# A change to a kernel

A Trainium2 kernel in raw Bass. Each change is traced through the code before it is run; then its result is given, and at the end why.

## The inputs

The reference program's inputs, by name, type and shape:

~~~text
dense_ctx: float32 [512, 16]
ids: int32 [512, 50]
tbl_0: float32 [1250, 300]
tbl_1: float32 [12500, 300]
tbl_2: float32 [1250, 300]
tbl_3: float32 [1250, 300]
tbl_4: float32 [1000, 300]
tbl_5: float32 [1000, 300]
tbl_6: float32 [1250, 300]
tbl_7: float32 [12500, 300]
tbl_8: float32 [12500, 300]
tbl_9: float32 [1250, 300]
tbl_10: float32 [1000, 300]
tbl_11: float32 [1250, 300]
tbl_12: float32 [12500, 300]
tbl_13: float32 [1000, 300]
tbl_14: float32 [1250, 300]
tbl_15: float32 [1250, 300]
tbl_16: float32 [1250, 300]
tbl_17: float32 [1250, 300]
tbl_18: float32 [1250, 300]
tbl_19: float32 [12500, 300]
tbl_20: float32 [1000, 300]
tbl_21: float32 [1000, 300]
tbl_22: float32 [1250, 300]
tbl_23: float32 [1250, 300]
tbl_24: float32 [1000, 300]
tbl_25: float32 [1000, 300]
tbl_26: float32 [1250, 300]
tbl_27: float32 [12500, 300]
tbl_28: float32 [1250, 300]
tbl_29: float32 [1000, 300]
tbl_30: float32 [1000, 300]
tbl_31: float32 [1000, 300]
tbl_32: float32 [1000, 300]
tbl_33: float32 [1000, 300]
tbl_34: float32 [1250, 300]
tbl_35: float32 [1000, 300]
tbl_36: float32 [1000, 300]
tbl_37: float32 [1250, 300]
tbl_38: float32 [1000, 300]
tbl_39: float32 [1250, 300]
tbl_40: float32 [1000, 300]
tbl_41: float32 [1000, 300]
tbl_42: float32 [1000, 300]
tbl_43: float32 [1250, 300]
tbl_44: float32 [1250, 300]
tbl_45: float32 [1250, 300]
tbl_46: float32 [1000, 300]
tbl_47: float32 [1000, 300]
tbl_48: float32 [1000, 300]
tbl_49: float32 [1000, 300]
r_label_embedding: float32 [512, 200, 300]
W_top1: float32 [216, 512]
b_top1: float32 [512]
W_top2: float32 [512, 256]
b_top2: float32 [256]
W_top3: float32 [256, 1]
L0_rec_w1: float32 [300, 8]
L0_rec_b1: float32 [8]
L0_rec_w2: float32 [8, 1]
L0_rec_w3: float32 [300, 8]
L0_rec_b3: float32 [8]
L0_rec_w4: float32 [8, 1]
L0_rec_w5: float32 [600, 300]
L0_rec_b5: float32 [300]
L0_rec_w6: float32 [300, 300]
L0_rec_b6: float32 [300]
L0_rec_w7: float32 [44850, 300]
L0_rec_b7: float32 [300]
L0_rec_w8: float32 [600, 300]
L0_rec_b8: float32 [300]
L0_rec_v: float32 [300, 4]
~~~

## The kernel

This version passes the check below. Lines that stand in the diff are not repeated here, as marked.

~~~python
from contextlib import ExitStack
import numpy as np
import concourse.bass as bass
from concourse import mybir
F32 = mybir.dt.float32
F32R = mybir.dt.float32r
I32 = mybir.dt.int32
ALU = mybir.AluOpType
ACT = mybir.ActivationFunctionType
AX = mybir.AxisListType
P = 128
B, F, E, K = 512, 50, 300, 200
T = 8
C = 4
BT = B // P
EC, ECH = 3, E // 3
CTX, H1, H2 = 16, 512, 256
KZ = K // 2
# ... lines 19 to 46 stand in the diff
            return ctx.enter_context(nc.sbuf_tensor(name, shape, dt))
        def pb(name, shape):
            return ctx.enter_context(nc.psum_tensor(name, shape, F32))
        def sem(name):
            return ctx.enter_context(nc.semaphore(name))
        stream = sb("stream", [P, GR, GF * E])
        vi, vj = (stream[:, FG, n * ROUNDS * TR * C:(n + 1) * ROUNDS * TR * C]
                  .rearrange("p (n c) -> p n c", c=C) for n in range(2))
        raw = sb("raw", [P, 2, TH * E])
# ... lines 56 to 72 stand in the diff
        junk = flat[:, part(JR * E)].rearrange("p (r e) -> p r e", r=JR)
        w5 = flat[0:ECH, part(2 * EC * E)].rearrange("p (c e) -> p c e", c=2 * EC)
        w6 = flat[0:ECH, part(EC * E)].rearrange("p (c e) -> p c e", c=EC)
        taken[0] = 0
        wt1 = flat[0:KZ, part(2 * H1)].rearrange("p (c n) -> p c n", c=2)
        wt1c = flat[0:CTX, part(H1)]
        ctxT = flat[0:CTX, part(B)]
        wt2 = flat[:, part(4 * H2)].rearrange("p (c n) -> p c n", c=4)
        wt3, bt1, bt2 = flat[:, part(2)], flat[:, part(4)], flat[:, part(2)]
        f7s = flat[:, part(E)]
        f7T = flat[0:ECH, part(EC * P)].rearrange("p (c b) -> p c b", c=EC)
        zT = flat[0:KZ, part(2 * P)].rearrange("p (c b) -> p c b", c=2)
# ... lines 85 to 101 stand in the diff
        pr = sb("pr", [P, 2, 2, F])
        absum = sb("absum", [P, F])
        padded = sb("padded", [P, F], I32)
        padrow = sb("padrow", [P, F])
        nmax = sb("nmax", [P, 2])
        psum_ = sb("psum_", [P, 2])
# ... lines 108 to 114 stand in the diff
        s_v = sem("v_loaded")
        s_wa = sem("w5_w6_w8_loaded")
        s_top = sem("top_weights_loaded")
        s_gat = [sem(f"gathered_{n}") for n in range(GR)]
        s_raw = [sem(f"w7_loaded_{s}") for s in range(2)]
        s_wh = sem("w7_high_ready")
        s_wl = sem("w7_low_ready")
        s_lab = [sem(f"labels_loaded_{s}") for s in range(LR)]
        s_ident = sem("ident_ready")
        s_wsp = sem("score_weights_summed")
        s_wsc = sem("score_weights_ready")
        s_g = sem("g_ready")
        s_gp = sem("g_product_ready")
        s_jf = sem("junk_free")
        s_ajf = sem("act_junk_free")
        s_df = sem("diag_free")
        s_sc = sem("scores_ready")
        s_e1 = sem("score_exp_ready")
        s_ab = sem("abs_ready")
        s_ms = sem("mask_steps")
        s_mx = sem("max_ready")
        s_p = sem("softmax_exp_ready")
        s_rd = sem("rden_ready")
        s_d = [sem("diag1_ready"), sem("diag2_ready")]
# ... lines 139 to 149 stand in the diff
        s_o8t = sem("o8_taken")
        s_lu = sem("labels_used")
        s_z = sem("z_ready")
        s_zt = sem("z_taken")
# ... lines 154 to 168 stand in the diff
            sp.dma_start(wsw, a["w13"]).then_inc(s_pre, 16)
            sp.dma_start(vi, a["vi"]).then_inc(s_v, 16)
            sp.dma_start(vj, a["vj"]).then_inc(s_v, 16)
            sp.dma_start(w5, a["w5"].rearrange("(c p) e -> p c e", p=ECH)).then_inc(s_wa, 16)
            sp.dma_start(w6, a["w6"].rearrange("(c p) e -> p c e", p=ECH)).then_inc(s_wa, 16)
            sp.dma_start(w8[:, :, :], a["w8"].rearrange("(c p) e -> p c e", p=ECH)).then_inc(s_wa, 16)
# ... lines 175 to 191 stand in the diff
            sp.dma_start(wt2, a["wt2"].rearrange("(c p) n -> p c n", p=P)).then_inc(s_top, 16)
            sp.dma_start(wt3, a["wt3"]).then_inc(s_top, 16)
            sp.dma_start(bt1, a["bt1"]).then_inc(s_top, 16)
            sp.dma_start(bt2, a["bt2"]).then_inc(s_top, 16)
            with sp.Fori(1, CHUNKS // LR) as r:
                for s in range(LR):
                    sp.wait_ge(s_lu, LR * (r - 1) + s + 1)
                    sp.dma_start(stream[:, s, :], a["lab"][bass.ds(LR * r + s, 1), :, :].rearrange("c p n -> (c p) n"))\
                      .then_inc(s_lab[s], 16)
# ... lines 201 to 207 stand in the diff
            pool.wait_ge(s_ident, 2)
            pool.affine_select(out=ident[:, :], in_=ident[:, :], compare_op=ALU.not_equal, fill=1.0, base=0,
                               pattern=[[-1, P]], channel_multiplier=1).then_inc(s_ident, 1)
            pool.wait_ge(s_ids, 16)
            for t in range(BT):
                for f in range(F):
                    slot, _ = group(t, f // GF)
                    if f % GF == 0:
                        n = FG * t + f // GF
                        if n == FG:
                            pool.wait_ge(s_g, 1)
                        if n >= GR:
                            pool.wait_ge(s_df, GF * (n - GR + 1) + DR)
                    at = f % GF * E
                    pool.indirect_dma_start(stream[:, slot, at:at + E], None, a[f"tbl_{f}"],
                                            bass.IndirectOffsetOnAxis(ids[:, t, f:f + 1], 0)).then_inc(s_gat[slot], 16)
            with pool.Fori(0, ROUNDS) as r:
                for s in range(2):
# ... lines 226 to 232 stand in the diff
            dve.tensor_tensor(vi, vi, vj, ALU.mult).then_inc(s_gp, 1)
            dve.wait_ge(s_gp, 1)
            dve.tensor_reduce(g[:, :], vi, AX.X, ALU.add).then_inc(s_g, 1)
            dve.wait_ge(s_wsp, 1)
            for n in range(2):
                dve.tensor_copy(wsc[:, n, :], acc[:, n, 0:E + 1]).then_inc(s_wsc, 1)
            dve.wait_ge(s_wsc, 2)
            def score(t, grp, i, j):
                slot, _ = group(t, grp)
                f = DR * i + j
                for s in range(2):
                    dve.wait_ge(s_jf, scored(t) + 2 * (GF * grp + f) + s + 1)
                    dve.scalar_tensor_tensor(junk[:, s, :], stream[:, slot, bass.ds(f * E, E)], 1.0,
                                             wsc[:, s, 0:E], ALU.mult, ALU.mult,
                                             accum_out=sa[:, s, bass.ds(GF * grp + f, 1)]).then_inc(s_jf, 1)
            def softmax(t):
                dve.wait_ge(s_ab, t + 1)
                dve.tensor_scalar(padded[:, :], absum[:, :], 0.0, None, ALU.is_equal).then_inc(s_ms, 1)
                dve.wait_ge(s_ms, 4 * t + 1)
                dve.wait_ge(s_e1, 2 * (t + 1))
                for s in range(2):
                    dve.copy_predicated(es[:, s, :], padded[:, :], padrow[:, :]).then_inc(s_ms, 1)
                dve.wait_ge(s_ms, 4 * t + 3)
                dve.tensor_reduce(nmax[:, :], es[:, :, :], AX.X, ALU.max).then_inc(s_ms, 1)
                dve.wait_ge(s_ms, 4 * t + 4)
                dve.tensor_scalar(nmax[:, :], nmax[:, :], -1.0, None, ALU.mult).then_inc(s_mx, 1)
                dve.wait_ge(s_p, 2 * (t + 1))
                dve.reciprocal(rden[:, t % 2, :], psum_[:, :]).then_inc(s_rd, 1)
            for t in range(-1, BT):
                for grp in range(FG):
                    if t + 1 < BT:
                        slot, count = group(t + 1, grp)
                        dve.wait_ge(s_gat[slot], count)
                    if t < 0:
                        with dve.Fori(0, 2) as i:
                            for j in range(DR):
                                score(0, grp, i, j)
                        continue
                    if t == 0:
                        dve.wait_ge(s_ident, 3)
                    with dve.Fori(0, 2) as i:
                        for j in range(DR):
                            f = GF * grp + DR * i + j
                            dve.wait_ge(s_df, F * t + f + 1)
                            dve.tensor_scalar(diag[:, j, 0, :], ident[:, :], pr[:, t % 2, 0, bass.ds(f, 1)], None,
                                              ALU.mult).then_inc(s_d[0], 1)
                            if t + 1 < BT:
# ... lines 280 to 307 stand in the diff
                        t = 2 * h + c // LC
                        dve.wait_ge(s_o8, t + 1)
                        dve.wait_ge(s_zt, t + 1)
                        dve.tensor_tensor(o8[:, :], po8[:, 0:E], o6[:, bass.ds(t, 1), :].rearrange("p t e -> p (t e)"),
                                          ALU.add).then_inc(s_o8t, 1)
                        dve.wait_ge(s_o8t, t + 1)
                    dve.wait_ge(s_lab[c % LR], 16 * (2 * LC // LR * h + c // LR + 1))
                    for k in range(LK):
                        sl = stream[:, c % LR, k * E:(k + 1) * E]
                        col = c % LC * LK + k
# ... lines 318 to 324 stand in the diff
                slot, _ = group(t, grp)
                f = DR * i + j
                act.wait_ge(s_ajf, F * t + GF * grp + f + 1)
                act.activation(ajunk, stream[:, slot, bass.ds(f * E, E)], ACT.Abs,
                               accum_out=absum[:, bass.ds(GF * grp + f, 1)]).then_inc(s_ajf, 1)
            def softmax(t):
                act.wait_ge(s_ajf, F * (t + 1) + 1)
                act.nop().then_inc(s_ab, 1)
                act.wait_ge(s_jf, scored(t + 1) + JR)
                for s in range(2):
                    act.activation(es[:, s, :], sa[:, s, :], ACT.Exp, bias=wsc[:, s, E:E + 1]).then_inc(s_e1, 1)
                act.wait_ge(s_mx, t + 1)
                for s in range(2):
                    act.activation(pr[:, t % 2, s, :], es[:, s, :], ACT.Exp, bias=nmax[:, s:s + 1],
                                   accum_out=psum_[:, s:s + 1]).then_inc(s_p, 1)
                act.wait_ge(s_p, 2 * (t + 1))
            def chunks(ap):
                return ap.rearrange("p (c b) -> p c b", b=P)
            def tail(t, n):
                if n:
                    act.wait_ge(s_tp, (STEPS - 1) * t + n)
                if n == 0:
                    act.wait_ge(s_pool, t + 1)
                    act.wait_ge(s_rd, t + 1)
                    for s in range(2):
# ... lines 350 to 360 stand in the diff
                    ins = act.activation(f6s, xp[:, 1, 0:E], ACT.Copy)
                elif n == 5:
                    ins = act.activation(f6T, chunks(xp[0:ECH, 0, 0:EC * P]), ACT.Copy)
                elif n == 6:
                    ins = act.activation(o6[:, t, :], xp[:, 2, 0:E], ACT.Copy)
                ins.then_inc(s_te, 1)
            for t in range(-1, BT):
                if t >= 1:
                    tail(t - 1, 0)
                for grp in range(FG):
                    if t + 1 < BT:
                        slot, count = group(t + 1, grp)
                        act.wait_ge(s_gat[slot], count)
                        if t >= 0:
                            act.wait_ge(s_ms, 4 * (t + 1))
                    with act.Fori(0, 2) as i:
                        for j in range(DR):
                            f = GF * grp + DR * i + j
                            if t >= 0:
                                act.wait_ge(s_df, F * t + f + 1)
                                act.wait_ge(s_ident, 3)
                                act.activation(diag[:, j, 1, :], ident[:, :], ACT.Copy,
                                               scale=pr[:, t % 2, 1, bass.ds(f, 1)]).then_inc(s_d[1], 1)
                            if t + 1 < BT:
                                absum_of(t + 1, grp, i, j)
                    if t >= 1:
                        tail(t - 1, grp + 1)
                if t >= 1:
                    tail(t - 1, FG + 1)
                if t + 1 < BT:
                    softmax(t + 1)
            for n in range(STEPS):
# ... lines 393 to 428 stand in the diff
                act.activation(f7T, chunks(xp[0:ECH, 0, 0:EC * P]), ACT.Copy).then_inc(s_che, 1)
            def tower(t):
                act.wait_ge(s_ml, 4 * t + 1)
                act.activation(zT, chunks(xp[0:KZ, 0, 0:2 * P]), ACT.Copy).then_inc(s_mle, 1)
                act.wait_ge(s_top, 16 * 7)
                act.wait_ge(s_ml, 4 * t + 2)
                for m in range(4):
                    ins = act.activation(h1T[:, m, :], xp[:, 1, m * P:(m + 1) * P], ACT.Relu, bias=bt1[:, m:m + 1])
                ins.then_inc(s_mle, 1)
                act.wait_ge(s_ml, 4 * t + 3)
                for m in range(2):
                    ins = act.activation(h2T[:, m, :], xp[:, 2, m * P:(m + 1) * P], ACT.Relu, bias=bt2[:, m:m + 1])
                ins.then_inc(s_mle, 1)
                act.wait_ge(s_ml, 4 * t + 4)
                act.activation(y_sb[:, bass.ds(t * P, P)], xp[0:1, 0, 0:P], ACT.Copy).then_inc(s_mle, 1)
            act.wait_ge(s_cf, TR * (ROUNDS - 1) + TLAST + CR)
            chain(0)
            with act.Fori(0, BT - 1) as t:
                act.wait_ge(s_o8, t + 1)
# ... lines 448 to 454 stand in the diff
                ins = pe.matmul(acc[:, n, 0:E + 1], w12[:, n, :], wsw[:, n, :], start=True, stop=True)
            ins.then_inc(s_wsp, 1)
            pe.wait_ge(s_ident, 3)
            pe.wait_ge(s_wa, 16 * 7)
            pe.wait_ge(s_wsc, 2)
            pe.nop().then_inc(s_df, DR)
            pe.nop().then_inc(s_cf, CR)
            pe.nop().then_inc(s_ajf, 1)
            pe.nop().then_inc(s_zt, 1)
            def weighted(t, grp, i, j, start, stop):
                slot, _ = group(t, grp)
                f = DR * i + j
                for s in range(2):
                    pe.wait_ge(s_d[s], F * t + GF * grp + f + 1)
                    ins = pe.matmul(acc[:, 2 * (t % 2) + s, 0:E], diag[:, j, s, :], stream[:, slot, bass.ds(f * E, E)],
                                    start=start, stop=stop, skip_group_check=True)
                ins.then_inc(s_df, 1)
            def tail(t, n):
                pe.wait_ge(s_te, STEPS * t + n)
                if n == 1:
                    for s in range(2):
                        for c in range(EC):
# ... lines 477 to 483 stand in the diff
                    bank, row, left, right = {2: (2, 0, qT, w5), 4: (1, 1, hT, w6), 6: (2, 3, f6T, w8)}[n]
                    count = 2 * EC if n == 2 else EC
                    pe.matmul(xp[:, bank, 0:E], ones[:, :], brow[:, row, :], start=True, stop=False)
                    for c in range(count):
                        ins = pe.matmul(xp[:, bank, 0:E], left[:, c, :], right[:, c, :], start=False,
                                        stop=c == count - 1)
                ins.then_inc(s_tp, 1)
            for t in range(BT):
                for grp in range(FG):
                    slot, count = group(t, grp)
                    pe.wait_ge(s_gat[slot], count)
                    if grp in (0, FG - 1):
                        for f in range(GF):
                            weighted(t, grp, f // DR, f % DR, grp == 0 and f == 0, grp > 0 and f == GF - 1)
                    else:
                        with pe.Fori(0, 2) as i:
                            for j in range(DR):
                                weighted(t, grp, i, j, False, False)
                    if t >= 1:
                        tail(t - 1, grp + 1)
                pe.wait_ge(s_df, F * (t + 1) + DR)
                pe.nop().then_inc(s_pool, 1)
                if t >= 1:
                    tail(t - 1, STEPS - 1)
            for n in range(1, STEPS):
                tail(BT - 1, n)
# ... lines 510 to 543 stand in the diff
                    ins = pe.transpose(xp[0:ECH, 0, c * P:(c + 1) * P], f7s[:, c * ECH:(c + 1) * ECH], ident[:, :])
                ins.then_inc(s_ch, 1)
                pe.wait_ge(s_che, 2 * t + 2)
                if not isinstance(t, int):
                    pe.wait_ge(s_o8t, t)
                for c in range(EC):
                    ins = pe.matmul(po8[:, 0:E], f7T[:, c, :], w8[:, EC + c, :], start=c == 0, stop=c == EC - 1)
                ins.then_inc(s_o8, 1)
            def tower(t):
                pe.wait_ge(s_lu, LC * (t + 1))
                for c in range(2):
                    ins = pe.transpose(xp[0:KZ, 0, c * P:(c + 1) * P], z[:, c * KZ:(c + 1) * KZ], ident[:, :])
                ins.then_inc(s_ml, 1)
                pe.wait_ge(s_ml, 4 * t + 1)
                pe.nop().then_inc(s_zt, 1)
                pe.wait_ge(s_mle, 4 * t + 1)
                pe.wait_ge(s_top, 16 * 7)
                for m in range(4):
                    ms = slice(m * P, (m + 1) * P)
                    for c in range(2):
                        pe.matmul(xp[:, 1, ms], wt1[:, c, ms], zT[:, c, :], start=c == 0, stop=False)
                    ins = pe.matmul(xp[:, 1, ms], wt1c[:, ms], ctxT[:, bass.ds(t * P, P)], start=False, stop=True)
                ins.then_inc(s_ml, 1)
                pe.wait_ge(s_mle, 4 * t + 2)
                for m in range(2):
                    for c in range(4):
                        ins = pe.matmul(xp[:, 2, m * P:(m + 1) * P], wt2[:, c, m * P:(m + 1) * P], h1T[:, c, :],
                                        start=c == 0, stop=c == 3)
                ins.then_inc(s_ml, 1)
                pe.wait_ge(s_mle, 4 * t + 3)
                for c in range(2):
                    ins = pe.matmul(xp[0:1, 0, 0:P], wt3[:, c:c + 1], h2T[:, c, :], start=c == 0, stop=c == 1)
                ins.then_inc(s_ml, 1)
                pe.wait_ge(s_mle, 4 * t + 4)
            chain(0)
            with pe.Fori(0, BT - 1) as t:
                chain(t + 1)
                tower(t)
            tower(BT - 1)
def layout(inputs):
# ... lines 584 to 592 stand in the diff
    d["w7"] = w7[halves].reshape(ROUNDS, 2, P, TH * E)
# ... lines 594 to 600 stand in the diff
    d["w24"] = np.stack([np.repeat(f[f"L0_rec_w{n}"], P, 1) for n in (2, 4)], 1)
    for n in (5, 6, 8):
        d[f"w{n}"] = f[f"L0_rec_w{n}"]
    for n in (5, 6, 7, 8):
        d[f"b{n}"] = f[f"L0_rec_b{n}"]
    d["lab"] = f["r_label_embedding"].reshape(BT, P, LC, LK * E).transpose(0, 2, 1, 3).reshape(BT * LC, P, LK * E)
    d["wt1"], d["wt2"] = f["W_top1"], f["W_top2"]
    d["wt3"] = np.ascontiguousarray(f["W_top3"].reshape(2, P).T)
    d["bt1"] = np.ascontiguousarray(f["b_top1"].reshape(4, P).T)
    d["bt2"] = np.ascontiguousarray(f["b_top2"].reshape(2, P).T)
    d["ctxT"] = np.ascontiguousarray(f["dense_ctx"].T)
    return {k: np.ascontiguousarray(x) for k, x in d.items()}
def kernel(**inputs):
    import concourse.bacc as bacc
    from concourse.bass_utils import run_bass_kernel_spmd
    nc = bacc.Bacc("TRN2", target_bir_lowering=False, num_devices=1)
    arrays = layout({k: np.asarray(v) for k, v in inputs.items()})
    aps = {k: nc.dram_tensor(f"in_{k}", v.shape, mybir.dt.from_np(v.dtype), kind="ExternalInput").ap()
           for k, v in arrays.items()}
    out = nc.dram_tensor("out_y", (B, 1), F32, kind="ExternalOutput").ap()
    build(nc, aps, out)
    r = run_bass_kernel_spmd(nc, [{f"in_{k}": v for k, v in arrays.items()}], core_ids=[0])
    return r.results[0]["out_y"]
~~~

## The check

Each version is built for the chip and then run in the instruction-level simulator with its race detector on. The run must end, and the outputs must be finite and agree with the reference within bounds. A version can fail by a data race, a semaphore race, a deadlock, NaN or inf, wrong values, a read of memory that it has not written, or a refusal by the build. The simulator fills memory that was never written with NaN and refuses most reads of bytes that still belong to an earlier tile.

## Change 1, to the kernel above

~~~diff
--- before.py
+++ after.py
@@ -19,28 +19,38 @@
 PAD = float(np.float32(-2 ** 32 + 1))
 PAIRS = E * (E - 1) // 2
 DG, TP = 5, 125
-TR = DG * E // TP
-ROUNDS = -(-PAIRS // (DG * E))
-LAST = PAIRS - (ROUNDS - 1) * DG * E
-TLAST = -(-LAST // TP)
-PLAST = LAST - (TLAST - 1) * TP
-HW = E + E // 2
+MIX = 2 * TP
+MR = (E - MIX) // 2
+TR = 2 + 2 * DG
+ROUNDS = E // 2 // DG
+TLAST = TR - 1
+HD = E + E // 2
+REP = HD - MIX
+assert MR * DG == TP and ROUNDS * DG * 2 == E
 TH = TR // 2
 GF = 10
 FG = F // GF
 GR = 8
 DR = 5
 JR = 2
-XB = 3
-CR = 3
+XB = 4
+CR = 4
 LK = 10
 LR = 8
 LC = K // LK
 assert TR % XB == 0 and TR % CR == 0 and (2 * LC) % LR == 0 and LK == GF and GF == 2 * DR and DR * 2 % JR == 0
+def block(k):
+    if k < 2:
+        return k, None
+    return (2, k - 2) if k < 2 + DG else (3, (k - 1 - DG) % DG)
 def pair_order():
-    q = np.arange(ROUNDS * DG * E)
-    i, d = q % E, q // E + 1
-    return i, (i + d) % E, q < PAIRS
+    p = np.arange(TP)
+    row = np.stack([MIX + MR * k + p // DG if k < 2 else TP * (block(k)[0] - 2) + p for k in range(TR)])
+    shift = np.stack([p % DG if k < 2 else 0 * p + block(k)[1] for k in range(TR)])
+    step = DG * (1 + np.arange(ROUNDS))[:, None, None]
+    i, j, n = (row + shift) + 0 * step, row + step, row + 0 * step
+    there = (step - shift < E // 2) | (n < TP) | (n >= E - (E // 2 - TP))
+    return i % E, j % E, there
 def build(nc, a, out):
     with ExitStack() as ctx:
         def sb(name, shape, dt=F32):
@@ -56,17 +66,17 @@
         w7h = sb("w7h", [P, 2, TH * E], F32R)
         w7l = sb("w7l", [P, 2, TH * E], F32R)
         q_sb = raw[:, 1, 0:2 * E].rearrange("p (a e) -> p a e", a=2)
-        f6s = q_sb[:, 0, :]
+        f6s, h_sb = q_sb[:, 0, :], q_sb[:, 1, :]
         qT = raw[0:ECH, 1, 2 * E:2 * E + 2 * EC * P].rearrange("p (c b) -> p c b", c=2 * EC)
         hT, f6T = qT[:, 0:EC, :], qT[:, EC:2 * EC, :]
         w12 = raw[0:T, 1, 0:2 * P].rearrange("p (a n) -> p a n", a=2)
         wsw = raw[0:T, 1, 2 * P:2 * P + 2 * (E + 1)].rearrange("p (a n) -> p a n", a=2)
-        cross = sb("cross", [P, BT, DG * E])
-        flat = cross[:, :, :].rearrange("p t n -> p (t n)")
+        first = sb("first", [P, TR, B])
+        flat = first[:, :, :].rearrange("p t n -> p (t n)")
         taken = [0]
         def part(n):
             taken[0] += n
-            assert taken[0] <= BT * DG * E
+            assert taken[0] <= TR * B
             return slice(taken[0] - n, taken[0])
         diag = flat[:, part(DR * 2 * P)].rearrange("p (r a n) -> p r a n", r=DR, a=2)
         wsc = flat[:, part(2 * (E + 1))].rearrange("p (a n) -> p a n", a=2)
@@ -85,17 +95,16 @@
         h1T = flat[:, part(4 * P)].rearrange("p (c b) -> p c b", c=4)
         h2T = flat[:, part(2 * P)].rearrange("p (c b) -> p c b", c=2)
         y_sb = flat[0:1, part(B)]
-        crossTh = sb("crossTh", [P, CR, B], F32R)
-        crossTl = sb("crossTl", [P, CR, B], F32R)
+        z, o8 = flat[:, part(K)], flat[:, part(E)]
+        second = sb("second", [P, 4, B])
+        crossh = sb("crossh", [P, CR, B], F32R)
+        crossl = sb("crossl", [P, CR, B], F32R)
         w8 = sb("w8", [ECH, 2 * EC, E])
-        hh = sb("hh", [P, BT, HW])
         o6 = sb("o6", [P, BT, E])
         g = sb("g", [P, ROUNDS * TR])
         ident = sb("ident", [P, P])
         brow = sb("brow", [1, 4, E])
         ones = sb("ones", [1, P])
-        z = sb("z", [P, K])
-        o8 = sb("o8", [P, E])
         ids = sb("ids", [P, BT, F], I32)
         sa = sb("sa", [P, 2, F])
         es = sb("es", [P, 2, F])
@@ -108,7 +117,7 @@
         rden = sb("rden", [P, 2, 2])
         acc = pb("acc", [P, BT, 512])
         xp = pb("xp", [P, XB, 512])
-        po8 = pb("po8", [P, 512])
+        po8 = xp[:, XB - 1, :]
         ajunk = po8[:, 0:E]
         s_ids = sem("ids_loaded")
         s_pre = sem("pool_weights_loaded")
@@ -139,11 +148,13 @@
         s_pool = sem("pools_summed")
         s_te = sem("tail_evacuated")
         s_tp = sem("tail_products")
+        s_hw = sem("h_written")
+        s_fi = [sem(f"first_factors_loaded_{n}") for n in range(4)]
+        s_se = [sem(f"second_factors_loaded_{n}") for n in range(4)]
         s_cr = sem("cross_ready")
-        s_xt = sem("cross_transposed")
-        s_ch_ = sem("crossT_high_ready")
-        s_cl = sem("crossT_low_ready")
-        s_cf = sem("crossT_free")
+        s_crh = sem("cross_high_ready")
+        s_cl = sem("cross_low_ready")
+        s_cf = sem("cross_free")
         s_ch = sem("chain_products")
         s_che = sem("chain_evacuated")
         s_o8 = sem("o8_summed")
@@ -154,15 +165,19 @@
         s_ml = sem("tower_products")
         s_mle = sem("tower_evacuated")
         s_out = sem("out_written")
-        block = ctx.enter_context(nc.Block())
+        h_plain = nc.dram_tensor("h_plain", (HD, B), F32, kind="Internal").ap()
+        h_copies = nc.dram_tensor("h_copies", (REP, DG, B), F32, kind="Internal").ap()
+        engines = ctx.enter_context(nc.Block())
         def scored(t):
             return 2 * F * t
         def group(t, n):
             n = FG * t + n
             return n % GR, 16 * GF * (n // GR + 1)
+        HWRITES = 6
         STEPS = 7
         CHUNKS = BT * LC
-        @block.sync
+        AHEAD = 2
+        @engines.sync
         def _(sp):
             sp.dma_start(ids[:, :, :], a["ids"].rearrange("(t p) f -> p t f", p=P)).then_inc(s_ids, 16)
             sp.dma_start(w12, a["w24"]).then_inc(s_pre, 16)
@@ -175,17 +190,65 @@
             for n, name in enumerate(("b5", "b6", "b7", "b8")):
                 sp.dma_start(brow[0:1, n, :], a[name].rearrange("(o e) -> o e", o=1)).then_inc(s_wa, 16)
             sp.dma_start(raw[:, 0, :], a["w7"][0, 0]).then_inc(s_raw[0], 16)
-            sp.wait_ge(s_pool, BT)
-            for s in range(LR):
-                sp.dma_start(stream[:, s, :], a["lab"][s]).then_inc(s_lab[s], 16)
+            def copies(ap):
+                return ap.unsqueeze(1).broadcast_to([ap.shape[0], DG, ap.shape[1]])
+            for t in range(BT):
+                bs = slice(t * P, (t + 1) * P)
+                sp.wait_ge(s_te, STEPS * t + 4)
+                sp.dma_start(h_plain[0:E, bs].rearrange("(c p) b -> p c b", p=ECH), hT).then_inc(s_hw, 16)
+                sp.dma_start(h_plain[E:E + ECH, bs], hT[:, 0, :]).then_inc(s_hw, 16)
+                sp.dma_start(h_plain[E + ECH:HD, bs], hT[0:HD - E - ECH, 1, :]).then_inc(s_hw, 16)
+                at = E - MIX
+                sp.dma_start(h_copies[0:at, :, bs], copies(hT[ECH - at:ECH, 2, :])).then_inc(s_hw, 16)
+                sp.dma_start(h_copies[at:at + ECH, :, bs], copies(hT[:, 0, :])).then_inc(s_hw, 16)
+                sp.dma_start(h_copies[at + ECH:REP, :, bs], copies(hT[0:REP - at - ECH, 1, :])).then_inc(s_hw, 16)
+            def second_factors(r, n):
+                if n < 2:
+                    src = h_copies[bass.ds(DG * r + DG + MR * n, MR), :, :].rearrange("r a b -> (r a) b")
+                else:
+                    src = h_plain[bass.ds(DG * r + DG + TP * (n - 2), TP), :]
+                sp.dma_start(second[0:TP, n, :], src).then_inc(s_se[n], 16)
+            def first_factors(k):
+                n, shift = block(k)
+                if k < 2:
+                    src = bass.AP(h_plain.tensor, (MIX + MR * k) * B, [[B, MR], [B, DG], [1, B]])
+                else:
+                    src = h_plain[TP * (n - 2) + shift:TP * (n - 1) + shift, :]
+                sp.dma_start(first[0:TP, k, :], src).then_inc(s_fi[n], 16)
+            sp.wait_ge(s_hw, 16 * HWRITES * BT)
+            sp.wait_ge(s_tp, (STEPS - 1) * (BT - 1) + 4)
+            for n, k in ((0, 0), (1, 1), (2, 2)):
+                second_factors(0, n)
+                first_factors(k)
             sp.wait_ge(s_te, STEPS * BT)
             sp.dma_start(raw[:, 1, :], a["w7"][0, 1]).then_inc(s_raw[1], 16)
-            with sp.Fori(1, ROUNDS) as r:
-                for s in range(2):
-                    sp.wait_ge(s_wl, 2 * r + s - 1)
-                    sp.dma_start(raw[:, s, :], a["w7"][bass.ds(r, 1), s, :, :].rearrange("r p n -> (r p) n"))\
-                      .then_inc(s_raw[s], 16)
-            sp.wait_ge(s_xt, TR * (ROUNDS - 1) + TLAST)
+            for k in range(3, TR):
+                first_factors(k)
+                if k == DG:
+                    second_factors(0, 3)
+            def w7_half(r, s):
+                sp.wait_ge(s_wl, 2 * r + s - 1)
+                src = a["w7"][r, s] if isinstance(r, int) else a["w7"][bass.ds(r, 1), s, :, :].rearrange("r p n -> (r p) n")
+                sp.dma_start(raw[:, s, :], src).then_inc(s_raw[s], 16)
+            def round_loads(r, more):
+                sp.wait_ge(s_cr, TR * (r - 1) + 2)
+                second_factors(r, 0)
+                second_factors(r, 1)
+                w7_half(r, 1)
+                sp.wait_ge(s_cr, TR * (r - 1) + 2 + DG)
+                second_factors(r, 2)
+                if more:
+                    w7_half(r + 1, 0)
+                sp.wait_ge(s_cr, TR * r)
+                second_factors(r, 3)
+            w7_half(1, 0)
+            for r in range(1, LR + 1):
+                round_loads(r, True)
+                sp.dma_start(stream[:, r - 1, :], a["lab"][r - 1]).then_inc(s_lab[r - 1], 16)
+            with sp.Fori(LR + 1, ROUNDS - 1) as r:
+                round_loads(r, True)
+            round_loads(ROUNDS - 1, False)
+            sp.wait_ge(s_cr, TR * (ROUNDS - 1) + TLAST)
             sp.dma_start(wt1, a["wt1"][0:K, :].rearrange("(c p) n -> p c n", p=KZ)).then_inc(s_top, 16)
             sp.dma_start(wt1c, a["wt1"][K:K + CTX, :]).then_inc(s_top, 16)
             sp.dma_start(ctxT, a["ctxT"]).then_inc(s_top, 16)
@@ -201,7 +264,7 @@
             sp.wait_ge(s_mle, 4 * BT)
             sp.dma_start(out.rearrange("b o -> o b"), y_sb).then_inc(s_out, 16)
             sp.wait_ge(s_out, 16)
-        @block.gpsimd
+        @engines.gpsimd
         def _(pool):
             pool.memset(ident[:, :], 0.0).then_inc(s_ident, 1)
             pool.memset(ones[:, :], 1.0).then_inc(s_ident, 1)
@@ -226,7 +289,7 @@
                     pool.wait_ge(s_wh, 2 * r + s + 1)
                     pool.tensor_tensor(w7l[:, s, :], raw[:, s, :], w7h[:, s, :].bitcast(F32), ALU.subtract)\
                         .then_inc(s_wl, 1)
-        @block.vector
+        @engines.vector
         def _(dve):
             dve.memset(padrow[:, :], PAD).then_inc(s_jf, JR)
             dve.wait_ge(s_v, 32)
@@ -280,28 +343,35 @@
                                 score(t + 1, grp, i, j)
                 if t + 1 < BT:
                     softmax(t + 1)
-            def product(r, d):
-                dve.tensor_tensor(cross[:, :, d * E:(d + 1) * E], hh[:, :, 0:E],
-                                  hh[:, :, bass.ds(DG * r + d + 1, E)], ALU.mult).then_inc(s_cr, 1)
-            def low(r, k, rows):
+            def cross(r, k):
+                n, place = TR * r + k, block(k)[0]
+                if k in (0, 1, 2, 2 + DG):
+                    if isinstance(r, int) and r == 0:
+                        dve.wait_ge(s_fi[place], 16 * (1 if k < 2 else DG))
+                    dve.wait_ge(s_se[place], 16 * (r + 1))
+                if not (isinstance(r, int) and r == 0 and k < XB):
+                    dve.wait_ge(s_cl, n - XB + 1)
+                dve.scalar_tensor_tensor(xp[0:TP, k % XB, :], first[0:TP, k, :], g[0:TP, bass.ds(n, 1)],
+                                         second[0:TP, place, :], ALU.mult, ALU.mult).then_inc(s_cr, 1)
+            def low(r, k):
                 n = TR * r + k
-                dve.wait_ge(s_ch_, n + 1)
-                dve.scalar_tensor_tensor(crossTl[0:rows, k % CR, :], xp[0:rows, k % XB, :], g[0:rows, bass.ds(n, 1)],
-                                         crossTh[0:rows, k % CR, :].bitcast(F32), ALU.mult, ALU.subtract)\
-                   .then_inc(s_cl, 1)
-            def round_(r, tiles, rows_last, more):
-                for k in range(tiles):
-                    low(r, k, TP if k + 1 < tiles else rows_last)
-                    for d in range(DG):
-                        if more and k == min((E * (d + 1) - 1) // TP, TR - 1):
-                            dve.wait_ge(s_xt, TR * r + k + 1)
-                            product(r + 1, d)
-            dve.wait_ge(s_tp, (STEPS - 1) * (BT - 1) + 4)
-            for d in range(DG):
-                product(0, d)
-            with dve.Fori(0, ROUNDS - 1) as r:
-                round_(r, TR, TP, True)
-            round_(ROUNDS - 1, TLAST, PLAST, False)
+                dve.wait_ge(s_crh, n + 1)
+                dve.tensor_tensor(crossl[0:TP, k % CR, :], xp[0:TP, k % XB, :], crossh[0:TP, k % CR, :].bitcast(F32),
+                                  ALU.subtract).then_inc(s_cl, 1)
+            dve.wait_ge(s_te, STEPS * BT)
+            for k in range(TR):
+                cross(0, k)
+                if k >= AHEAD:
+                    low(0, k - AHEAD)
+            with dve.Fori(1, ROUNDS - 1) as r:
+                for k in range(TR):
+                    cross(r, k)
+                    low(r if k >= AHEAD else r - 1, (k - AHEAD) % TR)
+            for k in range(TLAST):
+                cross(ROUNDS - 1, k)
+                low(ROUNDS - 1 if k >= AHEAD else ROUNDS - 2, (k - AHEAD) % TR)
+            for k in range(TLAST - AHEAD, TLAST):
+                low(ROUNDS - 1, k)
             with dve.Fori(0, BT // 2) as h:
                 for c in range(2 * LC):
                     if c % LC == 0:
@@ -318,7 +388,7 @@
                         ins = dve.tensor_tensor_reduce(sl, sl, o8[:, :], 1.0, 0.0, ALU.mult, ALU.add,
                                                        z[:, col:col + 1])
                     ins.then_inc(s_lu, 1)
-        @block.scalar
+        @engines.scalar
         def _(act):
             act.wait_ge(s_wsc, 2)
             def absum_of(t, grp, i, j):
@@ -350,11 +420,12 @@
                         ins = act.activation(q_sb[:, s, :], acc[:, 2 * (t % 2) + s, 0:E], ACT.Copy,
                                              scale=rden[:, t % 2, s:s + 1])
                 elif n == 1:
+                    if t:
+                        act.wait_ge(s_hw, 16 * HWRITES * t)
                     for s in range(2):
                         ins = act.activation(qT[:, EC * s:EC * (s + 1), :], chunks(xp[0:ECH, s, 0:EC * P]), ACT.Copy)
                 elif n == 2:
-                    act.activation(hh[:, t, 0:E], xp[:, 2, 0:E], ACT.Copy)
-                    ins = act.activation(hh[:, t, E:HW], xp[:, 2, 0:HW - E], ACT.Copy)
+                    ins = act.activation(h_sb, xp[:, 2, 0:E], ACT.Copy)
                 elif n == 3:
                     ins = act.activation(hT, chunks(xp[0:ECH, 0, 0:EC * P]), ACT.Copy)
                 elif n == 4:
@@ -393,36 +464,26 @@
                 tail(BT - 1, n)
             def high(r, s):
                 act.wait_ge(s_raw[s], 16 * (r + 1))
-                if not isinstance(r, int):
+                if not (isinstance(r, int) and r == 0):
                     act.wait_ge(s_cf, TR * r + TH * (s - 1) + CR)
                 act.activation(w7h[:, s, :], raw[:, s, :], ACT.Copy).then_inc(s_wh, 1)
-            def evacuate(r, k, rows):
+            def cross_high(r, k):
                 n = TR * r + k
-                act.wait_ge(s_xt, n + 1)
+                act.wait_ge(s_cr, n + 1)
                 act.wait_ge(s_cf, n + 1)
-                act.activation(crossTh[0:rows, k % CR, :], xp[0:rows, k % XB, :], ACT.Copy,
-                               scale=g[0:rows, bass.ds(n, 1)]).then_inc(s_ch_, 1)
-            def round_(r, tiles, rows_last, more):
+                act.activation(crossh[0:TP, k % CR, :], xp[0:TP, k % XB, :], ACT.Copy).then_inc(s_crh, 1)
+            def round_(r, tiles, more):
                 for k in range(tiles):
-                    evacuate(r, k, TP if k + 1 < tiles else rows_last)
-                    if k == 2 and not (isinstance(r, int) and r == 0):
+                    cross_high(r, k)
+                    if k == 2:
                         high(r, 1)
                     if k == 8 and more:
                         high(r + 1, 0)
-            act.wait_ge(s_g, 1)
             high(0, 0)
-            high(0, 1)
-            round_(0, TR, TP, False)
-            act.wait_ge(s_raw[0], 32)
-            act.wait_ge(s_cf, TR - TH + CR)
-            act.activation(w7h[:, 0, :], raw[:, 0, :], ACT.Copy).then_inc(s_wh, 1)
+            round_(0, TR, True)
             with act.Fori(1, ROUNDS - 1) as r:
-                round_(r, TR, TP, True)
-            act.wait_ge(s_raw[1], 16 * ROUNDS)
-            act.wait_ge(s_cf, TR * (ROUNDS - 1) + CR)
-            act.activation(w7h[:, 1, :], raw[:, 1, :], ACT.Copy).then_inc(s_wh, 1)
-            for k in range(TLAST):
-                evacuate(ROUNDS - 1, k, TP if k + 1 < TLAST else PLAST)
+                round_(r, TR, True)
+            round_(ROUNDS - 1, TLAST, False)
             def chain(t):
                 act.activation(f7s, acc[:, bass.ds(t, 1), 0:E].rearrange("p t e -> p (t e)"), ACT.Copy).then_inc(s_che, 1)
                 act.wait_ge(s_ch, t + 1)
@@ -448,7 +509,7 @@
                 chain(t + 1)
                 tower(t)
             tower(BT - 1)
-        @block.tensor
+        @engines.tensor
         def _(pe):
             pe.wait_ge(s_pre, 32)
             for n in range(2):
@@ -477,7 +538,7 @@
                             ins = pe.transpose(xp[0:ECH, s, c * P:(c + 1) * P], q_sb[:, s, c * ECH:(c + 1) * ECH],
                                                ident[:, :])
                 elif n in (3, 5):
-                    src = hh[:, t, :] if n == 3 else f6s
+                    src = h_sb if n == 3 else f6s
                     for c in range(EC):
                         ins = pe.transpose(xp[0:ECH, 0, c * P:(c + 1) * P], src[:, c * ECH:(c + 1) * ECH], ident[:, :])
                 else:
@@ -510,34 +571,22 @@
             pe.wait_ge(s_te, STEPS * BT)
             for t in range(BT):
                 pe.matmul(acc[:, t, 0:E], ones[:, :], brow[:, 2, :], start=True, stop=False, skip_group_check=True)
-            def transpose(r, k, rows):
-                hi = (TP * k + rows - 1) // E
-                if k == 0 or hi > (TP * k - 1) // E:
-                    pe.wait_ge(s_cr, DG * r + hi + 1)
-                for t in range(BT):
-                    ins = pe.transpose(xp[0:rows, k % XB, t * P:(t + 1) * P], cross[:, t, TP * k:TP * k + rows], ident[:, :])
-                ins.then_inc(s_xt, 1)
-            def multiply(r, k, rows, last=False):
+            def multiply(r, k, last=False):
                 if k % TH == 0:
                     pe.wait_ge(s_wl, 2 * r + k // TH + 1)
                 pe.wait_ge(s_cl, TR * r + k + 1)
                 s, cols = k // TH, slice(k % TH * E, (k % TH + 1) * E)
                 for t in range(BT):
                     bs = slice(t * P, (t + 1) * P)
-                    for left, right in ((crossTh, w7h), (crossTh, w7l), (crossTl, w7h)):
-                        ins = pe.matmul(acc[:, t, 0:E], left[0:rows, k % CR, bs], right[0:rows, s, cols],
-                                        start=False, stop=last and left is crossTl, skip_group_check=True)
+                    for left, right in ((crossh, w7h), (crossh, w7l), (crossl, w7h)):
+                        ins = pe.matmul(acc[:, t, 0:E], left[0:TP, k % CR, bs], right[0:TP, s, cols],
+                                        start=False, stop=last and left is crossl, skip_group_check=True)
                 ins.then_inc(s_cf, 1)
-            transpose(0, 0, TP)
-            transpose(0, 1, TP)
             with pe.Fori(0, ROUNDS - 1) as r:
                 for k in range(TR):
-                    transpose(r + (k + 2) // TR, (k + 2) % TR, TP)
-                    multiply(r, k, TP)
+                    multiply(r, k)
             for k in range(TLAST):
-                if k + 2 < TLAST:
-                    transpose(ROUNDS - 1, k + 2, TP if k + 3 < TLAST else PLAST)
-                multiply(ROUNDS - 1, k, TP if k + 1 < TLAST else PLAST, last=k + 1 == TLAST)
+                multiply(ROUNDS - 1, k, last=k + 1 == TLAST)
             def chain(t):
                 pe.wait_ge(s_che, 2 * t + 1)
                 for c in range(EC):
@@ -584,9 +633,8 @@
     f = {k: np.ascontiguousarray(v) for k, v in inputs.items()}
     i, j, there = pair_order()
     lo, hi = np.minimum(i, j), np.maximum(i, j)
-    row = np.where(there, lo * (2 * E - 1 - lo) // 2 + hi - lo - 1, PAIRS)
     grid = np.full((ROUNDS, TR, P), PAIRS)
-    grid[:, :, 0:TP] = row.reshape(ROUNDS, TR, TP)
+    grid[:, :, 0:TP] = np.where(there, lo * (2 * E - 1 - lo) // 2 + hi - lo - 1, PAIRS)
     w7 = np.concatenate([f["L0_rec_w7"], np.zeros((1, E), np.float32)])
     d = {f"tbl_{n}": f[f"tbl_{n}"] for n in range(F)}
     halves = grid.reshape(ROUNDS, 2, TH, P).transpose(0, 1, 3, 2)
@@ -594,7 +642,7 @@
     v = np.concatenate([f["L0_rec_v"], np.zeros((1, C), np.float32)])
     for name, n in (("vi", i), ("vj", j)):
         at = np.full((ROUNDS, TR, P), E)
-        at[:, :, 0:TP] = np.where(there, n, E).reshape(ROUNDS, TR, TP)
+        at[:, :, 0:TP] = np.where(there, n, E)
         d[name] = np.ascontiguousarray(v[at.reshape(ROUNDS * TR, P).T])
     d["ids"] = f["ids"]
     d["w13"] = np.stack([np.concatenate([f[f"L0_rec_w{n}"].T, f[f"L0_rec_b{n}"][:, None]], 1) for n in (1, 3)], 1)
~~~

### Trace

**1. Hunks in order.**
- Constants: MIX=250, MR=25, TR=12, ROUNDS=30, TLAST=11, HD=450, REP=200, XB=CR=4; new pair order.
- Buffers: `h_sb` in raw[1]; `first` [12,512] replaces `cross` under `flat`; `z`, `o8` move into `flat`; `second` and 4-deep `crossh`/`crossl` are new; `hh` goes.
- PSUM: `po8` becomes xp bank 3.
- Semaphores: s_hw, s_fi[4], s_se[4] are new; s_cr, s_crh, s_cl, s_cf carry the cross stage.
- DRAM: `h_plain`, `h_copies`. The Block is renamed `engines`.
- SP: h writes, factor loads, w7 and label loads reordered.
- DVE: `cross` and `low`. ACT: tail 1 and 2, `cross_high`, `round_`. PE: transposes removed, `h_sb` as source.
- `layout`: index grid taken directly.

**2. Are all pairs covered once?** i=row+shift, j=row+step, so the distance is 5(r+1)-shift, which runs 1..150. Blocks k=2..6 hold rows 0..124 with shifts 0..4; k=7..11 hold rows 125..249 with shifts 1,2,3,4,0; k=0,1 hold rows 250..299 with p%5. Distances below 150 take every row. Distance 150 takes rows 0..124 (partners 150..274) and 275..299 (partners 125..149), so 150 pairs, each once. The omitted last tile k=11 has rows 125..249 at distance 150, all outside `there`. The count is 149*300+150=44850=PAIRS. Excluded entries inside used tiles point to the zero rows of w7 and v.

**3. Do the DRAM rows agree with it?** `h_plain` rows 300..399 take hT chunk 0, and 400..449 take 50 rows of chunk 1. `h_copies` starts at h row 250: at=50 rows from chunk 2, 100 from chunk 0, 50 from chunk 1, total 200. For k<2 the first factor uses `[[B, MR], [B, DG], [1, B]]`, giving row 250+25k+a+b with p=5a+b; that matches. The second reads copy row 5r+5+25n+a. At r=29, n=1 it ends at exactly 200. The plain reads end at 150+250=400. No read leaves its array or touches an unwritten row.

**4. Operand shapes of the DMAs.** The `first` destination is [125,512], while the source for k<2 is [25,5,512]: equal element counts and traversal order, but different ranks. Could the build refuse? The source overlap is only a repeated read, which the Trainium skill permits ("A source may repeat"). The destination partitions stay in dim 0. Whether rank equality is demanded is not shown by any line, and the Trainium skill does not say. It remains a risk, not a finding. `copies` has matching [50,5,128] or [100,5,128] shapes.

**5. Space.** Per partition: stream 96000; raw, w7h, w7l 43200; first 24576; second 8192; crossh/l 16384; w8 7200; o6 4800; g 1440; ident 512; brow 4800; ones 512; ids 800; sa, es, pr 1600; absum, padded, padrow 600; nmax, psum_, rden 32. The sum is 210648 against about 208 KiB, so about 2,200 remain. PSUM is 4+4=8 banks. In `flat` the first phase ends at 1280+602+600+1800+900=5182. The second ends at 5300 with `y_sb`, then z 5500 and o8 5800, within 6144. It fits.

**6. Tail stage.** Can ACT overwrite hT under the DMA? Before tail(t,1) it waits `s_hw, 16 * HWRITES * t`, exactly all 96t increments issued so far, since SP needs s_te≥7t+4 before more. t=1 needs 96; t=3 needs 288. SP's wait at 7t+4 is tail n=3, which writes hT. `h_sb` is written at n=2 after s_tp≥6t+2, and PE's read of q_sb was n=1. PE reads it after s_te≥7t+3. raw[1] is reloaded only after s_hw=384 and s_te=28; the latter follows the f6T product. Closed.

**7. `first` over old weights.** k=0,1,2 cover elements 0..1535: diag and part of wsc. The guards are s_hw=384 and `s_tp, (STEPS - 1) * (BT - 1) + 4`=22. PE's last weighted matmul precedes that tail, and the Trainium skill's TensorE page states that MATMULs complete in program order. The wsc readers finished before softmax(3), whose chain through s_jf and s_e1 precedes tail 3. k=3.. reaches junk, w5, w6 and is guarded by s_te=28, after products 2 and 4. No live reader remains.

**8. Cross pipeline, first trips.** DVE waits s_te≥28, so xp banks 0..2 and ajunk in bank 3 are finished. Cross 0 waits s_fi[0]≥16 and s_se[0]≥16; cross 2 waits s_fi[2]≥80; cross 7 waits s_fi[3]≥80. These are full totals. Cross 4 writes bank 0 after s_cl≥1; low 0 was issued at k=2 and itself waited s_crh≥1, so ACT and DVE have both finished that bank. ACT reads bank n only after s_cr≥n+1. Low reads that bank after s_crh≥n+1. No two engines meet in one bank.

Does removing ACT's `wait_ge(s_g, 1)` expose g? DVE writes and reads g. Pool waits s_g before group 5's gathers, and DVE later waits s_gat[5], so the chain returns to DVE.

**9. crossh/crossl reuse.** `cross_high` n waits s_cf≥n+1; starting at 4, this means multiply n-4 is complete. Low n inherits it through s_crh. PE multiply n waits s_cl≥n+1, which implies crossh too.

**10. Middle round, r=10.** SP waits s_cr≥110, refills second[0,1], then w7 half 1 at s_wl≥20, which is round 9's half 1. At s_cr≥115 it refills second[2], all five readers k=2..6 being done. Half 0 of round 11 waits s_wl≥21, from high(10,0), issued at ACT round 9 k=8 after s_cf≥118; its raw data was loaded one SP pass earlier. At s_cr≥120 second[3] is refilled. DVE round 10 waits s_se[n]≥176, one DMA outstanding per semaphore. ACT high(10,1) waits s_cf≥124: all 120 older multiplies, obtainable because DVE issues low 119 right after cross 121, and ACT has already made s_crh 120. No circular wait.

**11. Last round and after.** Crosses and lows total 359: the loop gives lows through 29·12+8, then 9 and 10 follow. PE ends at s_cf=363, equal to ACT's chain wait. SP's s_cr≥359 precedes the weights written over `first`. z and o8 lie in tiles 10 and 11, read before the final lows; those waited s_crh, thus s_cr. po8 in bank 3 is written after PE has waited for the last lows. Tower banks are 0..2, so DVE's po8 read meets no collision with the tower. Labels are loaded after s_te=28, when all pooling reads of stream are over.

**12. DVE legality.** `scalar_tensor_tensor` has two SBUF inputs and a pointer scalar, all starting at partition 0, with fp32 output to one PSUM bank. `low` has one PSUM input. Both are allowed.

**13. Weighing.** No race, cycle, unwritten read or wrong index was found. The riskiest new access is the DMA refill of `second` under DVE's reads, closed by `sp.wait_ge(s_cr, TR * (r - 1) + 2 + DG)` and its siblings. The residual doubt is the builder's view of the hand-built source access pattern, then the narrow SBUF margin. The forecast is a pass.

Verdict before the run: it passes the check (chance of passing: 80 in 100).

### Result

The version passed the check.

## Why change 1 passed

A near version failed with a semaphore race:

~~~text
SemaphoreRace: DVE (I-5152) waits for semaphore $146 first_factors_loaded >= 16, which can be met by SP (I-96) (incremented it to 16) and also by SP (I-100) (incremented it to 48): on hardware the wait may pass after either.
~~~

From that version to this one:

~~~diff
--- before.py
+++ after.py
@@ -150,5 +150,5 @@
         s_tp = sem("tail_products")
         s_hw = sem("h_written")
-        s_fi = sem("first_factors_loaded")
+        s_fi = [sem(f"first_factors_loaded_{n}") for n in range(4)]
         s_se = [sem(f"second_factors_loaded_{n}") for n in range(4)]
         s_cr = sem("cross_ready")
@@ -215,5 +215,5 @@
                 else:
                     src = h_plain[TP * (n - 2) + shift:TP * (n - 1) + shift, :]
-                sp.dma_start(first[0:TP, k, :], src).then_inc(s_fi, 16)
+                sp.dma_start(first[0:TP, k, :], src).then_inc(s_fi[n], 16)
             sp.wait_ge(s_hw, 16 * HWRITES * BT)
             sp.wait_ge(s_tp, (STEPS - 1) * (BT - 1) + 4)
@@ -346,7 +346,7 @@
             def cross(r, k):
                 n, place = TR * r + k, block(k)[0]
-                if isinstance(r, int) and r == 0:
-                    dve.wait_ge(s_fi, 16 * (k + 1))
                 if k in (0, 1, 2, 2 + DG):
+                    if isinstance(r, int) and r == 0:
+                        dve.wait_ge(s_fi[place], 16 * (1 if k < 2 else DG))
                     dve.wait_ge(s_se[place], 16 * (r + 1))
                 if not (isinstance(r, int) and r == 0 and k < XB):
~~~

The easiest place to break is round 0's first-factor loads. SP issues twelve DMAs into `first` with no wait on each other's completion, and DVE starts `cross` on them. The near version counted them all on one `s_fi` and waited `16 * (k + 1)`. Its message names that wait at 16, which I-96 and also I-100 could meet.

The rule comes from the message and from the Trainium skill's DMA page: two DMAs in flight on one semaphore can fill each other's count, so a partial total does not say which transfer landed.

This version uses `s_fi[n]` by place. Places 0 and 1 get one DMA each and DVE waits 16. Places 2 and 3 get five each, and `16 * (1 if k < 2 else DG)` waits 80, the full total, before `k == 2` and `k == 7`. No smaller total is awaited. `second` is safe too: each `s_se[n]` has one load outstanding, and SP refills a place only after an `s_cr` wait that follows its last reader.

On a chip. No chip run of this version is shown, and a pass in the simulator leaves that open.

The trace in hindsight. The forecast was right. Step 8 decided it by finding that 16, 80 and 80 are "full totals"; step 10 did the same for `s_se`. Step 7 is false at "The wsc readers finished before softmax(3)": ACT's Exp inside softmax(3) reads `bias=wsc[:, s, E:E + 1]`, flat elements 1580 and 1881, both in tile 3. Tile 3 is loaded only after `s_te` reaches 28, so the conclusion stands. The pass settles for build and simulator the doubts on the [25,5,512] source against a [125,512] destination (step 4) and on the about 2,200 spare bytes (step 5). Step 4 left the builder's rule open and did not guess.

To carry over. When several DMAs are in flight on one semaphore, check that every wait asks for the total of all increments issued so far, except those ordered after the wait or after the increments it counts; where a consumer needs only a part of that total, it can wait for the total all the same, as here at places 2 and 3, or that part can get its own semaphore.
